# A change to a kernel

A Trainium2 kernel in raw Bass. Each change is traced through the code before it is run; then its result is given, and at the end why.

## The inputs

From the reference program:

~~~python
kernel_name = 'mk_gps_d1_gnn_r8_8db45e'
~~~

The reference program's inputs, by name, type and shape:

~~~text
x: float32 [6250, 512]
src: int32 [100000]
dst: int32 [100000]
L0_gnn_W: float32 [512, 512]
L0_gnn_a_src: float32 [512]
L0_gnn_a_dst: float32 [512]
L0_gnn_bias: float32 [512]
L0_mix_Wqkv: float32 [1536, 512]
L0_mix_temperature: float32 [8, 1, 1]
L0_mix_Wproj: float32 [512, 512]
L0_mix_bproj: float32 [512]
L0_ffn_router_w: float32 [512, 8]
L0_ffn_w1: float32 [8, 512, 256]
L0_ffn_b1: float32 [8, 256]
L0_ffn_w2: float32 [8, 256, 512]
L0_ffn_b2: float32 [8, 512]
L0_ffn_gamma: float32 [8, 512]
L0_ffn_beta: float32 [8, 512]
~~~

## The kernel

This version passes the check below. Parts that the changes do not touch are left out, as marked.

~~~python
from contextlib import ExitStack
import numpy as np
import concourse.bass as bass
from concourse import mybir
F32 = mybir.dt.float32
BF16 = mybir.dt.bfloat16
I32 = mybir.dt.int32
U32 = mybir.dt.uint32
ALU = mybir.AluOpType
ACT = mybir.ActivationFunctionType
AX = mybir.AxisListType
ds = bass.ds
P = 128
N, D, E = 6250, 512, 100000
NT = -(-N // P)
NP = NT * P
LT = 8
ET = 784
EP = ET * P
GT = -(-E // P)
assert GT <= ET and ET % LT == 0
KC = D // P
# ... lines 23 to 29 left out
NO_NODE = 9999
LC = ET // LT
# ... lines 32 to 34 left out
NB = 7
BT = ET // NB
# ... lines 37 to 94 left out
    with eng.Fori(0, n // 2) as i:
        yield 2 * i + 1, 1, i, (2 * i, 0, i)
        yield 2 * i + 2, 0, i + 1, (2 * i + 1, 1, i)
def lagged(eng, n, depth, last=1, r=2):
    at = lambda tau: tuple((tau - k, (tau - k) % r, (tau - k) // r) if 0 <= tau - k < n else None for k in range(depth + 1))
    lo = depth + (n - last - depth) % r
    for tau in range(lo):
        yield at(tau)
    with eng.Fori(0, (n - last - lo) // r) as i:
        for q in range(r):
            yield tuple((r * i + (lo + q - k), (lo + q - k) % r, i + (lo + q - k) // r) for k in range(depth + 1))
    for tau in range(n - last, n + depth):
        yield at(tau)
class Steps:
    def __init__(self, eng, sem, k):
        self.eng, self.sem, self.k, self.base, self.n = eng, sem, k, 0, 0
    def round(self, r):
        assert self.n in (0, self.k), (self.n, self.k)
        self.base, self.n = r * self.k, 0
    def done(self, ins):
        self.n += 1
        ins.then_inc(self.sem, 1)
    def settle(self):
        self.eng.wait_ge(self.sem, self.base + self.n)
def gps_layer(nc, a, out):
    _, at = const_layout()
    dram = lambda name, shape, dt=F32: nc.dram_tensor(name, shape, dt).ap()
    h_rows = dram("h_rows", [NP, D])
    src_lo = dram("src_lo", [EP], BF16)
    ranges_d = dram("ranges_d", [NT, 2], I32)
    ends_d = dram("ends_d", [NP, 2])
    starts_d = dram("starts_d", [EP + NP, 2])
    alpha_d = dram("alpha_d", [EP])
    xf_rows = dram("xf_rows", [NP + 2 * P, D + NE])
    with ExitStack() as whole:
        def sem(name):
            return whole.enter_context(nc.semaphore(name))
        def sb(scope, name, shape, dt=F32):
            return scope.enter_context(nc.sbuf_tensor(name, shape, dt))
        def psum(scope, name, shape=(P, D), dt=F32):
            return scope.enter_context(nc.psum_tensor(name, list(shape), dt))
        held = {}
        def hold(eng, s, value):
            name = str(eng.engine)
            if name not in held:
                held[name] = sem(f"held_{len(held)}")
            eng.wait_ge(s, value)
            eng.sem_inc(held[name], 1)
        cst = sb(whole, "cst", list(a["consts"].shape))
        C = {n: cst[:, lo:hi] for n, (lo, hi) in at.items()}
        router = sb(whole, "router", [P, KC, NE])
        logits = sb(whole, "logits", [P, NT, NE])
        graph = whole.enter_context(ExitStack())
        qT = sb(graph, "qT", [P, KC, NP])
        src_col = sb(graph, "src_col", [P, ET], I32)
        dst_col = sb(graph, "dst_col", [P, ET])
        w_col = sb(graph, "w_col", [P, ET])
        k_head = sb(graph, "k_head", [P, KC, NH])
        fold_w = sb(graph, "fold_w", [P, KC, D])
        pbias = sb(graph, "pbias", [P, D])
        mean_all, rstd_all = (sb(graph, n, [P, NT]) for n in ("mean_all", "rstd_all"))
        ranges = sb(graph, "ranges", [1, NT * 2], I32)
        used_by = sb(graph, "used_by", [1, FREED], I32)
        with ExitStack() as sc:
            wqkv = sb(sc, "wqkv", [P, KC, 3 * D])
            temp = sb(sc, "temp", [P, KC])
            hi_col = sb(sc, "hi_col", [P, ET])
            es_lin = sb(sc, "es_lin", [P, ET])
            dst_row = sb(sc, "dst_row", [P, ET + 2], I32)
            at_dst = sb(sc, "at_dst", [P, ET, 2])
            ends = sb(sc, "ends", [P, NT, 2])
            hT = [sb(sc, f"hxnT{s}", [P, KC, P]) for s in (0, 1)]
            kb = [sb(sc, f"kb{s}", [P, D]) for s in (0, 1)]
            k_sum = sb(sc, "k_sum", [P, D])
            zb = sb(sc, "zb16", [1, D], BF16)
            ks_sb = sb(sc, "ks_sb", [P, KC])
            tile_at = sb(sc, "tile_at", [P, NT])
            tile_i, spot_i = (sb(sc, n, [P, NT], I32) for n in ("tile_i", "spot_i"))
            found = sb(sc, "found", [P, NT, 2])
            spot = sb(sc, "spot", [P, NT])
# ... lines 175 to 180 stand in the diff
            ps = ExitStack()
            w_nat = qT[:, 0, 0:KC * D].rearrange("p (c d) -> p c d", c=KC)
            dst_i, src_row = (qT[:, 1, k * ET:(k + 1) * ET].bitcast(I32) for k in (0, 1))
            last_bc = qT[0:NT, 1, 2 * ET:3 * ET].bitcast(I32)
            rtmp = qT[0:NT, 1, 3 * ET:5 * ET].rearrange("p (k e) -> p k e", k=2)
            lin_i = qT[0:LC, 2, 0:LT * P].bitcast(I32)
            lin_lo = qT[0:LC, 2, LT * P:2 * LT * P].bitcast(BF16)[:, 0:LT * P]
            avec = qT[:, 3, 0:2 * KC].rearrange("p (c o) -> p c o", c=KC)
            nothing = qT[:, 2, 2 * LT * P:2 * LT * P + 2 * ET]
            last_i = qT[0:BT, 3, 16:16 + NB].bitcast(I32)
            parts_i = qT[0:BT, 3, 32:32 + 2 * NB].bitcast(I32).rearrange("p (k b) -> p k b", k=2)
            parts = qT[0:BT, 3, 64:64 + 2 * NB].rearrange("p (k b) -> p k b", k=2)
            by_lo = qT[0:BT, 3, 128:128 + NB * P].rearrange("p (b k) -> p b k", b=NB)
            by_hi = qT[0:BT, 3, 1152:1152 + NB * NT].rearrange("p (b k) -> p b k", b=NB)
# ... lines 195 to 205 stand in the diff
                off_ps = psum(ps, "off_ps")
                use_ps = psum(ps, "use_ps")
                tally_ps, before_ps, all_ps = (psum(ps, n) for n in ("tally_ps", "before_ps", "all_ps"))
                zero_out = sem("zero_out")
                tally_done = sem("tally_done")
                nothing_ready, tallied = sem("nothing_ready"), sem("tallied")
                u_done = sem("u_done")
# ... lines 213 to 233 stand in the diff
                        nc.gpsimd.memset(nothing, 0.0).then_inc(nothing_ready, 1)
# ... lines 235 to 246 stand in the diff
                        last.then_inc(tally_done, 1)
# ... lines 248 to 253 stand in the diff
                        pe.wait_ge(ints, 17)
                        nc.tensor.matmul(use_ps[0:1, 0:FREED], rout[:, 6:7], rtmp[:, 0, 0:FREED], start=True, stop=True).then_inc(tri, 1)
                    @block.vector
# ... lines 257 to 263 stand in the diff
                        count.done(nc.vector.tensor_copy(parts, parts_i))
                        count.settle()
                        for k, hot, width in ((0, by_lo, P), (1, by_hi, NT)):
# ... lines 267 to 272 stand in the diff
                        step.done(nc.vector.tensor_scalar(src_row[:], src_row[:], P.bit_length() - 1, None, ALU.arith_shift_right))
                        step.done(nc.vector.tensor_copy(dst_col[:], dst_i[:]))
                        dve.wait_ge(tally_done, 1)
                        count.done(nc.vector.tensor_copy(tally, tally_ps[:, 0:NT]))
                        assert count.n == 5
                        base = C["tile_base"][0:NT, :]
                        for k in (0, 1):
                            step.done(nc.vector.tensor_scalar(rtmp[:, k, :], last_bc[:], base, float(k * P), ALU.subtract, ALU.is_lt))
                        step.settle()
                        step.done(nc.vector.tensor_copy(hi_col[:], src_row[:]))
                        dve.wait_ge(tally_done, 3)
                        count.done(nc.vector.tensor_tensor_scan(upto, C["ones_row"][:, 0:NT], all_ps[:, 0:NT], 0.0, ALU.mult, ALU.add))
                        count.settle()
                        count.done(nc.vector.tensor_tensor(upto, upto, all_ps[:, 0:NT], ALU.subtract))
                        count.settle()
                        count.done(nc.vector.tensor_tensor(upto, upto, before_ps[:, 0:NT], ALU.add))
                        count.settle()
                        count.done(nc.vector.tensor_scalar(tile_at[:], upto, float(ET - 1), None, ALU.min))
                        nc.vector.tensor_scalar(tile_i[:], upto, float(ET - 1), None, ALU.min)
                        nc.vector.tensor_scalar(prev_i[:], dst_row[:, 0:1], 0, None, ALU.max)
                        count.settle()
                        step.done(nc.vector.tensor_reduce(rout[:, 0:2], rtmp[:], AX.X, ALU.add))
                        step.settle()
                        step.done(nc.vector.tensor_scalar(rout[:, 4:6], rout[:, 0:2], float(ET - 2 * VT), None, ALU.min))
                        step.settle()
                        step.done(nc.vector.scalar_tensor_tensor(rout[:, 2:3], rout[:, 1:2], float(VT), rout[:, 4:5],
                                                                 ALU.add, ALU.subtract))
                        step.settle()
                        step.done(nc.vector.tensor_scalar(rout[:, 2:3], rout[:, 2:3], 1.0 / VT, 0.5 / VT - 0.5, ALU.mult, ALU.add))
                        step.settle()
                        step.done(nc.vector.tensor_copy(rout_i[:, 3:4], rout[:, 2:3]))
                        step.settle()
                        step.done(nc.vector.tensor_copy(rout[:, 2:3], rout_i[:, 3:4]))
                        step.settle()
                        step.done(nc.vector.tensor_scalar(rout[:, 3:4], rout[:, 2:3], 2.0, None, ALU.max))
                        assert step.n == 14
                        step.settle()
                        step.done(nc.vector.scalar_tensor_tensor(rout[:, 6:7], rout[:, 3:4], float(VT), rout[:, 5:6], ALU.mult, ALU.subtract))
                        step.done(nc.vector.tensor_scalar(rtmp[:, 0, 0:FREED], C["freed"][0:NT, :], rout[:, 5:6], None, ALU.is_ge))
                        step.settle()
                        step.done(nc.vector.tensor_tensor(rout[:, 6:7], rout[:, 6:7], rout[:, 4:5], ALU.add))
                        assert step.n == 17
                        dve.wait_ge(tri, 1)
                        nc.vector.scalar_tensor_tensor(rout_i[:, 0:1], rout[:, 3:4], float(1 << AT_BITS), rout[:, 4:5], ALU.mult, ALU.add)
                        step.done(nc.vector.tensor_copy(rout_i[:, 1:2], off_ps[0:NT, 0:1]))
                        dve.wait_ge(u_done, 1)
                        dve.wait_ge(nothing_ready, 2)
                        nc.vector.tensor_copy(u[:, :, 0:2], u_ps[:, 0:2 * KC].rearrange("p (c o) -> p c o", c=KC)).then_inc(ints, 1)
                        dve.wait_ge(tri, 2)
                        nc.vector.scalar_tensor_tensor(used_by[:], use_ps[0:1, 0:FREED], float(1 + VT), C["freed"][0:1, :], ALU.add, ALU.add).then_inc(ints, 1)
            with ExitStack() as nm:
                XR = 4
                front_sems = []
                def psem(name):
                    front_sems.append(sc.enter_context(nc.semaphore(name)))
                    return front_sems[-1]
                hb = kb
                gbias = w_col[:, 0:D]
                xb = [sb(nm, f"xb{s}", [P, D]) for s in range(XR)]
                bn, mv, sd = ([sb(nm, f"{n}{s}", [P, w]) for s in range(XR)] for n, w in (("bn", 6), ("mv", 2), ("sd", 2)))
                xn = [sb(nm, f"xn{s}", [P, D]) for s in range(XR)]
                e_rows = [sb(nm, f"e_rows{s}", [P, P]) for s in (0, 1)]
                near = [es_lin[:, s * P:(s + 1) * P].bitcast(I32) for s in range(XR)]
                sides = es_lin[:, XR * P:(XR + 2) * P].rearrange("p (k e) -> p k e", k=2)
                T_ps, h_ps, e_ps, turn_ps = ([psum(nm, f"{n}{s}") for s in (0, 1)] for n in ("T_ps", "h_ps", "e_ps", "e_turn_ps"))
                near_in = [sem(f"near_in{s}") for s in range(XR)]
                x_in = [psem(f"x_in{s}") for s in range(XR)]
                h_out = [psem(f"h_out{s}") for s in (0, 1)]
                g_in = psem("g_in")
                bn_ready, mv_ready, rstd_ready, xn_ready, T_done, xnT_ready, xnT_kept, e_done, e_held, turn_done, e_kept, h_done, hb_ready = (psem("n_" + n) for n in (
                    "bn_ready", "mv_ready", "rstd_ready", "xn_ready", "T_done", "xnT_ready", "xnT_kept", "e_done", "e_held", "turn_done", "e_kept", "h_done", "hb_ready"))
                sides_ready, searched = psem("n_sides_ready"), psem("n_searched")
                with nc.Block() as block:
                    @block.sync
                    def _(sp):
                        sp.sem_inc(xn_ready, XR)
                        for s in (0, 1):
                            sp.sem_inc(h_out[s], 16)
                        for now, _, _, _, _, _, back6 in lagged(sp, NT, 6, 1, XR):
                            if now:
# ... lines 353 to 359 stand in the diff
                                sp.wait_ge(hb_ready, t + 3)
# ... lines 361 to 366 stand in the diff
                            s = t % XR
                            if t >= XR:
                                pool.wait_ge(searched, t - XR + 1)
                            nc.gpsimd.indirect_dma_start(near[s], None, a["dst_tiles"], bass.IndirectOffsetOnAxis(ap=tile_i[:, t:t + 1], axis=0)).then_inc(near_in[s], 16)
                            pool.wait_ge(mv_ready, t + 1)
                            pool.wait_ge(xn_ready, t + 1)
                            nc.gpsimd.tensor_tensor(sd[s][:, 0:1], mv[s][:, 1:2], C["ln_eps"], ALU.add).then_inc(rstd_ready, 1)
                            nc.gpsimd.tensor_copy(mean_all[:, t:t + 1], mv[s][:, 0:1]).then_inc(rstd_ready, 1)
                            pool.wait_ge(rstd_ready, 3 * t + 2)
                            nc.gpsimd.tensor_tensor(rstd_all[:, t:t + 1], sd[s][:, 0:1], C["minus_half"], ALU.pow).then_inc(rstd_ready, 1)
                    @block.vector
                    def _(dve):
                        dve.sem_inc(T_done, XR)
                        dve.sem_inc(hb_ready, 2)
                        for now, back, _, back3 in lagged(dve, NT, 3, 1, XR):
                            if now:
                                t, s, i = now
                                dve.wait_ge(xn_ready, t + 1)
                                dve.wait_ge(x_in[s], 16 * i + 16)
                                nc.vector.bn_stats(bn[s][:], xb[s][:]).then_inc(bn_ready, 1)
                                hold(dve, bn_ready, t + 1)
                                nc.vector.bn_aggr(mv[s][:], bn[s][:]).then_inc(mv_ready, 1)
                                dve.wait_ge(near_in[s], 16 * i + 16)
                                hold(dve, searched, t)
                                nc.vector.tensor_scalar(sides[:, 0, :], near[s], C["node_id"][:, ds(t, 1)], None, ALU.is_lt).then_inc(sides_ready, 1)
                                nc.vector.tensor_scalar(sides[:, 1, :], near[s], C["node_id"][:, ds(t, 1)], None, ALU.is_equal).then_inc(sides_ready, 1)
                            if back:
                                t, s, i = back
                                dve.wait_ge(T_done, t + 1)
                                dve.wait_ge(rstd_ready, 3 * t + 3)
                                nc.vector.tensor_scalar(xn[s][:], xb[s][:], mean_all[:, ds(t, 1)], rstd_all[:, ds(t, 1)],
                                                        ALU.subtract, ALU.mult).then_inc(xn_ready, 1)
                            if now:
                                t, s, i = now
                                hold(dve, sides_ready, 2 * t + 2)
                                nc.vector.tensor_reduce(found[:, ds(t, 1), :].rearrange("p o k -> p (o k)"), sides, AX.X, ALU.add).then_inc(searched, 1)
                            if back3:
                                t, s, i = back3
                                if isinstance(t, int) and t == 0:
                                    dve.wait_ge(g_in, 16)
                                dve.wait_ge(h_done, t + 3)
                                dve.wait_ge(h_out[s % 2], 32 * i + 16 * (s // 2) + 16)
                                nc.vector.tensor_tensor(hb[s % 2][:], h_ps[s % 2][:], gbias, ALU.add).then_inc(hb_ready, 1)
                    @block.tensor
                    def _(pe):
                        for now, back, back2 in lagged(pe, NT, 2, 1, XR):
                            if now:
                                t, s, i = now
                                pe.wait_ge(xn_ready, t + 1 + XR)
                                pe.wait_ge(xnT_ready, t + 1)
                                for c in range(KC):
                                    last = nc.tensor.transpose(T_ps[s % 2][:, c * P:(c + 1) * P], xn[s][:, c * P:(c + 1) * P], C["ident"])
                                last.then_inc(T_done, 1)
                            if back:
                                t, s, i = back
                                pe.wait_ge(xnT_ready, t + 3)
                                pe.wait_ge(e_held, t + 1)
                                for c in range(KC):
# ... lines 425 to 430 stand in the diff
                            if back2:
                                t, s, i = back2
                                pe.wait_ge(e_held, t + 3)
                                pe.wait_ge(e_kept, t + 1)
                                nc.tensor.matmul(turn_ps[s % 2][:, 0:2], e_rows[s % 2][:], C["end_of_row"], start=True, stop=True).then_inc(turn_done, 1)
                    @block.scalar
                    def _(act):
                        for one in (xnT_ready, xnT_kept, e_held, turn_done, e_kept, h_done):
                            act.sem_inc(one, 2)
                        for now, back, back2 in lagged(act, NT, 2, 1, XR):
                            if now:
                                t, s, i = now
                                act.wait_ge(T_done, t + 1 + XR)
                                act.wait_ge(xnT_kept, t + 1)
                                act.wait_ge(h_done, t + 1)
                                nc.scalar.copy(hT[s % 2][:].rearrange("p c k -> p (c k)"), T_ps[s % 2][:]).then_inc(xnT_ready, 1)
                                hold(act, xnT_ready, t + 3)
                                nc.scalar.copy(qT[:, :, ds(t * P, P)], hT[s % 2][:]).then_inc(xnT_kept, 1)
                            if back:
                                t, s, i = back
                                act.wait_ge(e_done, t + 1)
                                act.wait_ge(turn_done, t + 1)
                                nc.scalar.copy(e_rows[s % 2][:], e_ps[s % 2][:, 0:P]).then_inc(e_held, 1)
                            if back2:
                                t, s, i = back2
                                hold(act, turn_done, t + 3)
                                nc.scalar.copy(ends[:, ds(t, 1), :], turn_ps[s % 2][:, 0:2].unsqueeze(1)).then_inc(e_kept, 1)
                        act.wait_ge(e_kept, NT + 2)
                        act.wait_ge(xnT_kept, NT + 2)
            def node_ranges(eng):
                second = []
                def load(t, n):
                    _, found = nc.values_load_multi_w_load_instructions(ranges[:, ds(2 * t, n + 1)], [eng.engine], min_val=0, max_val=max(ET // VT + 1 << AT_BITS, NT * ET),
                                                                        skip_runtime_bounds_check_because="the setup stage clamps each part before it writes it")
                    pairs, visits_to = [], eng.snap(found[1] & 0xFFFF)
                    for k in range(n):
                        first = nc.s_assert_within(eng.snap(found[2 * k] & ((1 << AT_BITS) - 1)), 0, ET - 2 * VT,
                                                   skip_runtime_bounds_check_because="the setup stage takes the minimum with ET - 2 * VT")
                        stop = eng.snap((visits_to + (found[2 * k] >> AT_BITS)) & 0xFFFF)
                        pairs.append((first, visits_to, stop))
                        visits_to = stop
                    return pairs
                def of(t):
                    if second:
                        return second.pop()
                    both = load(t, 1 if isinstance(t, int) else 2)
                    second.extend(both[1:])
                    return both[0]
                return of
            def tile_of(eng, first, start):
                offset = eng.snap(first - start * VT)
                return lambda v: nc.s_assert_within(eng.snap((v * VT + offset) & ((1 << AT_BITS) - 1)), 0, ET - VT,
                                                    skip_runtime_bounds_check_because="a node tile's visits end at most two edge tiles behind the last that is full")
            normed = [fold_w[:, s, :] for s in (0, 1)]
            rest = [fold_w[:, 2 + s, :] for s in (0, 1)]
            wproj, by_dim = wqkv[:, :, 0:D], wqkv[:, :, D:2 * D]
            abT, apart = (kb[b][:].rearrange("p (c k) -> p c k", c=KC) for b in (0, 1))
            pj.close()
            with ExitStack() as pj:
                lo_row = [sb(pj, f"lo_row{s}", [P, LT * P], BF16) for s in range(4)]
                hot = [sb(pj, f"hot{s}", [P, LT * P], BF16) for s in (0, 1)]
                es_part = sb(pj, "es_part", [P, 3, NT], BF16)
                es_left = sb(pj, "es_left", [P, 2, NT])
                mask, prod = ([sb(pj, f"{n}{s}", [P, LT, NT]) for s in (0, 1)] for n in ("mask", "prod"))
            with ExitStack() as sf:
                same, pen = (sb(sf, n, [P, ET + 1]) for n in ("same", "pen"))
                score, own_score, fore, back_to = (sb(sf, n, [P, ET]) for n in ("score", "own_score", "fore", "back_to"))
                through, outer = sb(sf, "through", [P, 2]), sb(sf, "outer", [P, 2])
                through_row, pen_row, line = sb(sf, "through_row", [1, 2, P]), sb(sf, "pen_row", [1, 2, P]), sb(sf, "line", [1, 2, P + 2])
                tile_rows = sb(sf, "tile_rows", [BT, NB, P])
                n_ps = [psum(sf, f"n_ps{c}") for c in range(KC)]
                k_ps, q_ps = (psum(sf, n) for n in ("k_ps", "q_ps"))
                row_ps = [psum(sf, f"row_ps{s}") for s in (0, 1)]
                line_ps, turn_ps = row_ps
                lo_in = [psem(f"lo_in{s}") for s in range(4)]
                ends_out, split = psem("ends_out"), psem("k_split")
                edges_in, starts_out, alpha_out, alpha_in = (sem(n) for n in ("edges_in", "starts_out", "alpha_out", "alpha_in"))
                apart_ready, hot_ready, rows_done, rows_free, mask_ready, cols_ready, hot_odd = (psem("k_" + n) for n in (
                    "apart", "hot_ready", "rows_done", "rows_free", "mask_ready", "cols_ready", "hot_odd"))
                xnT_ready, k_done, q_done, kb_ready, q_ready, n_done, ks_added, zeroed = (psem("p_" + n) for n in (
# ... lines 511 to 518 left out
                with nc.Block() as block:
                    @block.sync
                    def _(sp):
                        def load(c, b):
                            sp.dma_start(lo_row[b][:], src_lo[ds(c * (LT * P), LT * P)].partition_broadcast(P)).then_inc(lo_in[b], 16)
# ... lines 524 to 534 left out
                        sp.dma_start(pbias[:], a["pbias"].partition_broadcast(P)).then_inc(pb_in, 16)
# ... lines 536 to 564 left out
                    def _(act):
# ... lines 566 to 579 left out
                        for t, s, i, part, step in parted(act, (LOOKED, EXP_AT)):
# ... lines 581 to 592 left out
                            if not isinstance(t, int):
# ... lines 594 to 606 left out
                        for c in range(KC):
                            nc.scalar.activation(apart[:, c, :], k_ps[:, c * P:(c + 1) * P], ACT.Copy, scale=temp[:, c:c + 1]).then_inc(scaled, 1)
# ... lines 609 to 616 left out
                    def _(pe):
# ... lines 618 to 653 left out
                        for t, s, i, part, step in parted(pe, tuple(crossing)):
# ... lines 655 to 659 left out
                            for c in range(KC):
                                last = nc.tensor.matmul(k_ps[:], hT[s][:, c, :], wqkv[:, c, D:2 * D], start=(c == 0), stop=(c == KC - 1))
# ... lines 662 to 665 left out
                            for j in range(KC):
                                for c in range(KC):
                                    last = nc.tensor.matmul(q_ps[:, j * P:(j + 1) * P], wqkv[:, c, j * P:(j + 1) * P], hT[s][:, c, :],
# ... lines 669 to 685 left out
                        for c in range(KC):
                            cs = slice(c * P, (c + 1) * P)
                            for k in range(KC):
                                last = nc.tensor.matmul(k_ps[:, cs], wqkv[:, k, 2 * D + c * P:2 * D + (c + 1) * P], by_dim[:, k, cs],
# ... lines 690 to 696 left out
                    def _(dve):
# ... lines 698 to 766 left out
                        def flags():
                            then(V.tensor_copy(pen[:, 0:ET + 1], dst_row[:, 0:ET + 1]))
                            then(V.tensor_tensor(same[:], dst_row[:, 1:ET + 2], pen[:], ALU.is_equal))
                            then(V.tensor_tensor(outer[:, 0:1], dst_row[:, 1:2], dst_row[:, ET:ET + 1], ALU.is_equal))
# ... lines 771 to 847 left out
        with ExitStack() as ag:
# ... lines 849 to 864 left out
            row_in = [sem(f"row_in{j}") for j in range(ROWS)]
            own_in, x2_out, xf_out = ([sem(f"{n}{s}") for s in (0, 1)] for n in ("own_in", "x2_out", "xf_out"))
            part_step = sem("a_part_step")
            window_ready, router_in, landed = (sem("a_" + n) for n in ("window_ready", "router_in", "landed"))
            w_ready, row_used, summed, half_summed, total_ready = (sem("a_" + n) for n in (
                "w_ready", "row_used", "summed", "half_summed", "total_ready"))
            den_done, cap_ready, turned, inv_ready, wide_ready, spread_done, qd_ready, y_done, s_done = (sem("a_" + n) for n in (
                "den_done", "cap_ready", "turned", "inv_ready", "wide_ready", "spread_done", "qd_ready", "y_done", "s_done"))
            rs_step, mixed_ready, part_ready, elu_step, x2_step, x2_ready = (sem("a_" + n) for n in (
                "rs_step", "mixed_ready", "part_ready", "elu_step", "x2_step", "x2_ready"))
            bn_ready, mv_ready, var_ready, rstd_ready, nm_ready, xf_ready, T_done, xfT_ready, l_done, l_copied = (sem("a_" + n) for n in (
                "bn_ready", "mv_ready", "var_ready", "rstd_ready", "nm_ready", "xf_ready", "T_done", "xfT_ready", "l_done", "l_copied"))
            with nc.Block() as block:
# ... lines 878 to 884 left out
                def _(pool):
                    free_at = []
                    for n in range(ET):
# ... lines 888 to 895 left out
                        nc.gpsimd.indirect_dma_start(G[:, n % ROWS, :], None, h_rows, bass.IndirectOffsetOnAxis(ap=src_col[:, n:n + 1], axis=0)).then_inc(row_in[n % ROWS], 16)
                @block.scalar
                def _(act):
# ... lines 899 to 905 left out
                    for now, back, back2, back3, back4, back5, back6 in lagged(act, NT, 6, 3):
# ... lines 907 to 945 left out
                        if now:
                            t, s, i = now
                            if not isinstance(t, int) or t < NT - 2:
# ... lines 949 to 953 left out
                def _(pe):
# ... lines 955 to 990 left out
                    for now, back, _, _, back4, back5 in lagged(pe, NT, 5, 4):
# ... lines 992 to 998 left out
                        if now:
                            t, s, i = now
                            if not isinstance(t, int) or t < NT - 1:
                                spread(t + 1, 1 - s)
                            if not isinstance(t, int) or t < NT - 3:
                                turn(t + 3)
                            if not isinstance(t, int) or t < NT - 4:
# ... lines 1006 to 1031 left out
                def _(dve):
# ... lines 1033 to 1057 left out
                    def inverses(t):
                        dve.wait_ge(turned, t + 2)
                        dve.wait_ge(den_done, min(t + 2, NT) if isinstance(t, int) else t + 2)
# ... lines 1061 to 1066 left out
                    def visit(v, at_tile, opens):
                        for j in range(VT):
# ... lines 1069 to 1071 left out
                            nc.vector.tensor_scalar(W[:, j, :], window[:], dst_col[:, ds(at_tile + j, 1)], w_col[:, ds(at_tile + j, 1)],
# ... lines 1073 to 1083 left out
                    for now, back, back2, back3 in lagged(dve, NT, 3, 3):
                        if now:
# ... lines 1086 to 1091 left out
                            if not isinstance(t, int) or t < NT - 2:
                                inverses(t + 2)
                            if not isinstance(t, int) or t < NT - 3:
# ... lines 1095 to 1145 left out
        with ExitStack() as ex:
# ... lines 1147 to 1152 left out
            token_of = sb(ex, "token_of", [P, P], I32)
            PK = 8
            packs = -(-(ST + LEAD) // PK) + 1
            expert_pack = sb(ex, "expert_pack", [1, packs], I32)
            opens_pack = sb(ex, "opens_pack", [1, packs], I32)
            weights_in = sem("expert_weights_in")
            with ExitStack() as ro:
# ... lines 1160 to 1165 left out
                filled, filled_i = sb(ro, "filled", [P, NE]), sb(ro, "filled_i", [P, NE], I32)
                start = sb(ro, "start_of", [P, NE])
                slot_f, listed_i, part_i = sb(ro, "slot_f", [P, 2, NT]), sb(ro, "listed_i", [P, 2, NT], I32), sb(ro, "part_i", [P, 2, NT], I32)
# ... lines 1169 to 1181 left out
                weight_ready, nobody_ready, kept = sem("r_weight_ready"), sem("r_nobody_ready"), sem("r_kept")
                r_step, dif_ready, exp_ready, picks_ready, picks_counted, lo_ready, hi_ready, row_named, tile_named, hot_used = (
                    sem("r_" + n) for n in ("step", "dif_ready", "exp_ready", "picks_ready", "picks_counted", "lo_ready", "hi_ready", "row_named",
                                            "tile_named", "hot_used"))
                with nc.Block() as block:
# ... lines 1187 to 1196 left out
                    def _(pool):
                        nc.gpsimd.memset(nobody[:], 0.0).then_inc(nobody_ready, 1)
                        for dst, src in ((w1[:], a["w1"]), (w2[:], a["w2"]), (b1[:], a["b1"]), (b2[:], a["b2"].partition_broadcast(P)),
                                         (gamma[:], a["gamma"].partition_broadcast(P)), (beta[:], a["beta"].partition_broadcast(P))):
                            nc.gpsimd.dma_start(dst, src).then_inc(weights_in, 16)
# ... lines 1202 to 1225 left out
                        nc.tensor.matmul(ahead_ps[:, 0:NT * NE], C["before"], flat(picked_by[:]), start=True, stop=True)
# ... lines 1227 to 1332 left out
            with ExitStack() as ep:
# ... lines 1334 to 1337 left out
                idx_get, idx_add = ring(2, "idx_get", [P, IG], I32), ring(2, "idx_add", [P, IG], I32)
# ... lines 1339 to 1343 left out
                rows_in = [sem(f"xs_in{s}") for s in range(R8)]
                get_in, add_in, y_out = ([sem(f"{n}{s}") for s in (0, 1)] for n in ("get_in", "add_in", "y_out"))
                (w1_ready, T_done, T_ready, hid_done, hid_ready, o_done, z0_ready, z_ready, zbn_ready, zmv_ready,
                 zvar_ready, zsd_ready, zrn_ready, zn_ready, zg_ready, y_ready) = (sem("e_" + n) for n in (
# ... lines 1348 to 1352 left out
                def with_experts(eng, steps):
                    assert (ST - 1) % R8 == 0 and R8 == PK
                    found = None
                    for n, lags in enumerate(steps):
                        k = next(k for k, one in enumerate(lags) if one)
                        tau = lags[k][0] + k
                        if n % PK == 0:
                            j = tau // PK if isinstance(tau, int) else lags[k][2] + (lags[k][1] + k) // PK
# ... lines 1361 to 1366 left out
                def with_openings(eng, steps):
                    found = None
                    for n, lags in enumerate(steps):
                        k = next(k for k, one in enumerate(lags) if one)
                        tau = lags[k][0] + k
                        if n % PK == 0:
                            j = tau // PK if isinstance(tau, int) else lags[k][2] + (lags[k][1] + k) // PK
                            if not isinstance(j, int) or j > 0:
# ... lines 1375 to 1381 left out
                with nc.Block() as block:
                    @block.sync
                    def _(sp):
                        for now, _, back2, *_ in lagged(sp, -(-ST // IG), 4):
                            if now:
                                g, s, i = now
                                if not isinstance(g, int) or g >= 2:
                                    for b in range(s * IG, s * IG + IG):
                                        hold(sp, rows_in[b], 16 * i)
                                n = min(IG, ST - g * IG) if isinstance(g, int) else IG
                                sp.dma_start(idx_get[s][:, 0:n], token_of[:, ds(g * IG, n)]).then_inc(get_in[s], 16)
                            if back2:
                                g, s, i = back2
                                if not isinstance(g, int) or g >= 2:
                                    hold(sp, y_out[1], g * (8 * IG) - 8 * IG)
                                n = min(IG, ST - g * IG) if isinstance(g, int) else IG
                                sp.dma_start(idx_add[s][:, 0:n], token_of[:, ds(g * IG, n)]).then_inc(add_in[s], 16)
                    @block.gpsimd
                    def _(pool):
                        pool.wait_ge(weights_in, 16 * 6)
                        for opens_expert, (now, _, _, _, _, _, _, _, _, _, _, back11) in with_openings(pool, written_out(ST, 11, R8)):
                            if back11:
                                t, b, i = back11
                                s, i2 = halves(b, i)
                                if not isinstance(t, int) or t >= 4:
# ... lines 1407 to 1498 left out
                    def _(dve):
# ... lines 1500 to 1504 left out
                        for expert, (_, _, back2, back3, _, back5) in with_experts(dve, written_out(ST, 5, R8)):
# ... lines 1506 to 1524 left out
                            if back5:
# ... lines 1526 to 1528 left out
                                if not isinstance(t, int) or t >= 2:
# ... lines 1530 to 1554 left out
def lay_out(inputs):
# ... lines 1556 to 1558 left out
    src, dst = pad(f("src"), EP, 0), pad(f("dst"), EP, NO_NODE)
    around = np.concatenate([np.full(1, -1, dst.dtype), pad(f("dst"), EP, NP - 1), np.full(1, -1, dst.dtype)])
    temp = f("L0_mix_temperature").reshape(KC, 2)
    return {
        "consts": const_layout()[0],
        "x": pad(f("x"), NP, 0),
        "src_col": np.ascontiguousarray(src.reshape(ET, P).T), "dst_col": np.ascontiguousarray(dst.reshape(ET, P).T),
        "src_row": src.reshape(P, ET), "src_lin": np.ascontiguousarray(src.reshape(P, ET).T).reshape(LC, LT * P),
        "dst_row": np.stack([around[r * ET:r * ET + ET + 2] for r in range(P)]), "dst_last": np.ascontiguousarray(dst.reshape(ET, P)[:, P - 1]),
        "last_col": np.ascontiguousarray(dst.reshape(NB, BT, P)[:, :, P - 1].T), "dst_tiles": dst.reshape(ET, P),
        "wg": rows(f("L0_gnn_W").T), "w_nat": rows(f("L0_gnn_W")),
        "avec": rows(np.stack([f("L0_gnn_a_src"), f("L0_gnn_a_dst")], 1)),
        "gbias": f("L0_gnn_bias"), "pbias": f("L0_mix_bproj"),
        "wqkv": rows(f("L0_mix_Wqkv").T), "wproj": rows(f("L0_mix_Wproj").T),
        "temp": np.ascontiguousarray(np.repeat(temp, 64, axis=1).T),
# ... lines 1574 to 1588 left out
~~~

## The check

Each version is built for the chip and then run in the instruction-level simulator with its race detector on. The run must end, and the outputs must be finite and agree with the reference within bounds. A version can fail by a data race, a semaphore race, a deadlock, NaN or inf, wrong values, a read of memory that it has not written, or a refusal by the build. The simulator fills memory that was never written with NaN and refuses most reads of bytes that still belong to an earlier tile. The race detector takes semaphore waits and drains, with what follows from them, as order. Queue order serves between TensorE's matmuls and transposes, except in the row-tile case below; on another engine it does not order a compute instruction's write after an earlier compute instruction's read, whatever the distance. It also counts as data races, when nothing orders them, two engines on one PSUM bank and 32-partition quadrant, reads included; two matmuls from different row tiles of one tiling mode into one bank and quadrant; and two Pool instructions in which different Q7 cores both read or both write the same 16 partitions, the cores being counted from each operand's start partition. A wait on an engine's compute instruction covers its earlier compute instructions. Most reads of SBUF or PSUM bytes last written under another tensor's name are refused, padding included.

## Change 1, to the kernel above

~~~diff
--- before.py
+++ after.py
@@ -175,6 +175,8 @@
             prev_i = sb(sc, "prev_i", [P, 1], I32)
             prev = sb(sc, "prev", [P, 2])
             wproj_in = sem("wproj_in")
+            rout_i = sb(sc, "rout_i", [NT, 4], I32)
+            u_in, wg_in, wqkv_in, r_saved, r_loaded = (sem(n) for n in ("u_in", "wg_in", "wqkv_in", "range_saved", "range_loaded"))
             pj = ExitStack()
             u = sb(pj, "u", [P, KC, 32])
             wg = sb(pj, "wg", [P, KC, D])
@@ -195,11 +197,9 @@
             tally = qT[:, 3, 1536:1536 + NT]
             upto = qT[:, 3, 1600:1600 + NT]
             rout = sb(ps, "rout", [NT, 8])
-            rout_i = sb(ps, "rout_i", [NT, 4], I32)
             loaded = sem("setup_loaded")
             ints = sem("setup_ints")
             saved = sem("setup_saved")
-            r_loaded = sem("range_loaded")
             tri = sem("range_offsets")
             with ps:
                 u_ps = psum(ps, "u_ps")
@@ -213,21 +213,19 @@
                 with nc.Block() as block:
                     @block.sync
                     def _(sp):
-                        for dst, src in ((cst[:], a["consts"]), (wg[:], a["wg"]), (w_nat[:], a["w_nat"]),
-                                         (wqkv[:], a["wqkv"]), (avec[:], a["avec"]),
-                                         (temp[:], a["temp"]), (src_col[:], a["src_col"]),
-                                         (dst_i[:], a["dst_col"]), (lin_i[:], a["src_lin"]), (src_row[:], a["src_row"]),
-                                         (dst_row[:], a["dst_row"]), (last_i, a["last_col"]), (last_bc[:], a["dst_last"].partition_broadcast(NT))):
+                        for dst, src in ((last_i, a["last_col"]), (cst[:], a["consts"]), (lin_i[:], a["src_lin"]), (src_row[:], a["src_row"]), (dst_i[:], a["dst_col"]),
+                                         (dst_row[:], a["dst_row"]), (last_bc[:], a["dst_last"].partition_broadcast(NT))):
                             sp.dma_start(dst, src).then_inc(loaded, 16)
+                        sp.dma_start(avec[:], a["avec"]).then_inc(u_in, 16)
+                        sp.dma_start(w_nat[:], a["w_nat"]).then_inc(u_in, 16)
+                        sp.dma_start(wg[:], a["wg"]).then_inc(wg_in, 16)
                         sp.wait_ge(nothing_ready, 1)
                         sp.dma_start(starts_d[0:EP, :].rearrange("(p e) k -> p (e k)", p=P), nothing).then_inc(zero_out, 16)
+                        for dst, src in ((temp[:], a["temp"]), (src_col[:], a["src_col"]), (wqkv[:], a["wqkv"])):
+                            sp.dma_start(dst, src).then_inc(wqkv_in, 16)
                         sp.wait_ge(ints, 2)
                         sp.dma_start(src_lo.rearrange("(p c) -> p c", p=LC), lin_lo[:]).then_inc(saved, 16)
-                        sp.wait_ge(ints, 18)
-                        sp.dma_start(ranges_d, rout_i[:, 0:2]).then_inc(saved, 16)
-                        sp.wait_ge(saved, 32)
-                        sp.dma_start(ranges[:], ranges_d.rearrange("(o t) c -> o (t c)", o=1)).then_inc(r_loaded, 16)
-                        sp.wait_ge(r_loaded, 16)
+                        sp.wait_ge(saved, 16)
                         sp.wait_ge(zero_out, 16)
                     @block.gpsimd
                     def _(pool):
@@ -235,12 +233,6 @@
                         nc.gpsimd.memset(u[:], 0.0).then_inc(nothing_ready, 1)
                     @block.tensor
                     def _(pe):
-                        pe.wait_ge(loaded, 208)
-                        for k in range(KC):
-                            for j in range(KC):
-                                last = nc.tensor.matmul(u_ps[:, 2 * k:2 * k + 2], w_nat[:, j, k * P:(k + 1) * P],
-                                                        avec[:, j, :], start=(j == 0), stop=(j == KC - 1))
-                        last.then_inc(u_done, 1)
                         pe.wait_ge(tallied, 4)
                         for b in range(NB):
                             last = nc.tensor.matmul(tally_ps[:, 0:NT], by_lo[:, b, :], by_hi[:, b, :], start=(b == 0), stop=(b == NB - 1))
@@ -248,6 +240,12 @@
                         pe.wait_ge(tallied, 5)
                         nc.tensor.matmul(before_ps[:, 0:NT], C["before"], tally, start=True, stop=True).then_inc(tally_done, 1)
                         nc.tensor.matmul(all_ps[:, 0:NT], C["ones_row"], tally, start=True, stop=True).then_inc(tally_done, 1)
+                        pe.wait_ge(u_in, 32)
+                        for k in range(KC):
+                            for j in range(KC):
+                                last = nc.tensor.matmul(u_ps[:, 2 * k:2 * k + 2], w_nat[:, j, k * P:(k + 1) * P],
+                                                        avec[:, j, :], start=(j == 0), stop=(j == KC - 1))
+                        last.then_inc(u_done, 1)
                         pe.wait_ge(ints, 14)
                         nc.tensor.matmul(off_ps[0:NT, 0:1], C["before"][0:NT, 0:NT], rout[:, 3:4],
                                          start=True, stop=True).then_inc(tri, 1)
@@ -257,7 +255,7 @@
                     def _(dve):
                         step = Steps(dve, ints, 0)
                         count = Steps(dve, tallied, 0)
-                        dve.wait_ge(loaded, 208)
+                        dve.wait_ge(loaded, 32)
                         nc.vector.tensor_scalar(parts_i[:, 0, :], last_i, P - 1, None, ALU.bitwise_and)
                         count.done(nc.vector.tensor_scalar(parts_i[:, 1, :], last_i, P.bit_length() - 1, None, ALU.arith_shift_right))
                         count.settle()
@@ -267,6 +265,7 @@
                             count.done(nc.vector.tensor_tensor(hot, parts[:, k, :].unsqueeze(2).broadcast_to([BT, NB, width]),
                                                                C["iota_row"][0:BT, 0:width].unsqueeze(1).broadcast_to([BT, NB, width]), ALU.is_equal))
                         assert count.n == 4
+                        dve.wait_ge(loaded, 112)
                         step.done(nc.vector.tensor_scalar(lin_i[:], lin_i[:], P - 1, None, ALU.bitwise_and))
                         step.settle()
                         step.done(nc.vector.tensor_copy(lin_lo[:], lin_i[:]))
@@ -353,7 +352,11 @@
                                 t, s, i = now
                                 sp.wait_ge(xn_ready, t + 1)
                                 sp.dma_start(xb[s][:], a["x"][ds(t * P, P), :]).then_inc(x_in[s], 16)
+                                if isinstance(t, int) and t == XR + 1:
+                                    sp.wait_ge(r_saved, 16)
+                                    sp.dma_start(ranges[:], ranges_d.rearrange("(o t) c -> o (t c)", o=1)).then_inc(r_loaded, 16)
                                 if isinstance(t, int) and t == XR - 1:
+                                    sp.dma_start(ranges_d, rout_i[:, 0:2]).then_inc(r_saved, 16)
                                     sp.dma_start(gbias, a["gbias"].partition_broadcast(P)).then_inc(g_in, 16)
                             if back6:
                                 t, s, i = back6
@@ -361,6 +364,8 @@
                                 sp.dma_start(h_rows[ds(t * P, P), :], hb[s % 2][:]).then_inc(h_out[s % 2], 16)
                         for s in (0, 1):
                             sp.wait_ge(h_out[s], 16 * (len(range(s, NT, 2)) + 1))
+                        sp.wait_ge(r_loaded, 16)
+                        sp.wait_ge(wqkv_in, 48)
                     @block.gpsimd
                     def _(pool):
                         for t in range(NT):
@@ -425,6 +430,8 @@
                                     last = nc.tensor.matmul(e_ps[s % 2][c * 32:(c + 1) * 32, 0:P], u[:, c, :], hT[s % 2][:, c, :], start=True, stop=True)
                                 last.then_inc(e_done, 1)
                                 pe.wait_ge(hb_ready, t + 1)
+                                if isinstance(t, int) and t == 0:
+                                    pe.wait_ge(wg_in, 16)
                                 for c in range(KC):
                                     last = nc.tensor.matmul(h_ps[s % 2][:], hT[s % 2][:, c, :], wg[:, c, :], start=(c == 0), stop=(c == KC - 1))
                                 last.then_inc(h_done, 1)
~~~

### Trace

1. The diff, in order.
 - Scope `sc`: `rout_i` moves here from `ps`. `u_in, wg_in, wqkv_in, r_saved, r_loaded` are made with `sem`.
 - SP list: `loaded` now covers 7 loads instead of 13, with `last_i` and `cst` first. `avec` and `w_nat` go on `u_in`, `wg` on `wg_in`, and `temp, src_col, wqkv` on `wqkv_in`. The `ranges_d` store and the `ranges` load leave the block.
 - PE: the `u_ps` matmuls move behind the tally matmuls and wait on `u_in` 32.
 - DVE: the first wait drops from `loaded` 208 to 32, and a wait for 112 appears after `count.n == 4`.
 - Next block, SP: `rout_i` is stored at t = 3 and `ranges` is loaded at t = 5, with final waits for `r_loaded` and `wqkv_in`.
 - Next block, PE: `wg_in` 16 is awaited at t = 0.

2. Move of `rout_i`. Does the late store still read its bytes under its own name? The allocation is now in `sc`, which encloses both blocks. DVE writes `rout_i[:, 0:1]` and `rout_i[:, 1:2]` in the setup block, and the store takes columns 0:2 in the next block. Both columns have a writer, and the block boundary stands between. The growth is 16 bytes per partition at a wider scope. Closed.

3. Range store and load. `lagged(sp, NT, 6, 1, XR)` with NT = 49 gives lo = 6 + (49 - 1 - 6) % 4 = 8, so t = 0..7 are Python ints. At t = 3 the `ranges_d` store adds 16 to `r_saved`. At t = 5 SP waits for `r_saved` 16 and then loads `ranges`. Each semaphore has one DMA and is awaited at its full count. `r_loaded` 16 is awaited before the block ends, ahead of the printed readers in `node_ranges`. The DRAM read after write has its completion wait, as the Trainium skill page "DMA: Bandwidth & Descriptors" demands.

4. Late weights. `wqkv_in` gets 3 x 16 = 48 and is awaited only at 48, so any completion order meets the wait with all three landed. The destinations are `temp`, `src_col` and `wqkv`. The printed work of the setup and `nm` blocks reads none of them; the K and Q matmuls on `wqkv` come in a later block. `wg` lives in `pj`, which closes after the `nm` block. Its first read is at `back` t = 0, emitted statically at tau = 1, directly behind `pe.wait_ge(wg_in, 16)`, and that semaphore has one DMA. These accesses are ordered.

5. Moved `u_ps` matmuls. `w_nat` is `qT[:, 0, 0:2048]` and `avec` is `qT[:, 3, 0:8]`; they are two DMAs on `u_in`, awaited at 32 of 32. Could the move make a cycle? PE needs `tallied` 4, then `tallied` 5, then `u_in`. DVE reaches `tallied` 5 after `tally_done` 1, and its step 14 needs only `tally_done` 3, never `u_done`. PE then gets `ints` 14 and raises `tri` to 1. DVE waits for `u_done` only after `tri` 1, and PE issued the `u_ps` group before that. No cycle. `u_ps` is its own PSUM tensor, and DVE reads it after `u_done`.

6. SP waits. `sp.wait_ge(nothing_ready, 1)` rests on the Pool memset alone. `ints` 2 needs DVE past `loaded` 112, and all seven of those loads are issued earlier on SP. `saved` now has a single DMA and is awaited at 16. No hang appears. The removed `ints` 18 wait went with the moved store, and the block end now separates the writes from it.

7. DVE start. The lines are `dve.wait_ge(loaded, 32)` and then `nc.vector.tensor_scalar(parts_i[:, 0, :], last_i, ...)`. Who increments `loaded`? Seven loads do: `last_i`, `cst`, `lin_i`, `src_row`, `dst_i`, `dst_row`, `last_bc`, each `.then_inc(loaded, 16)`. SP issues all seven with no wait between them, so the total is 112. Does 32 mean that `last_i` and `cst` have landed?
 - `last_i` has BT = 784 / 7 = 112 partitions of 28 bytes, while `cst` is a wider constant table on 128 partitions.
 - The Trainium skill page "DMA: Bandwidth & Descriptors" states that completion is not FIFO per issuing engine, and that where DMAs in flight share one semaphore, increments of a later one can fill the count for an earlier one.
 - One admissible case: `last_i` gives 16 and `lin_i` gives 16, so the count is 32 with `cst` incomplete. `C["iota_row"]` is then read too early. Another: early increments of `lin_i` and `dst_i` help fill the 32 while `last_i` is still moving.

8. Is there another line that fixes which increments come first? Between the SP `dma_start` calls of that loop there is no `wait_ge`, and issue order on SP is not completion order. The new `dve.wait_ge(loaded, 112)` is sound because it takes the full sum, but it stands behind the reads of `last_i` and `C["iota_row"]`. `count.settle()` orders DVE's own work only. The threshold of 32 can therefore be met by different increments, and nothing closes it.

9. Does PE inherit the same weakness? It reads `C["before"]` after `tallied` 5. The fifth count increment is issued after the wait for 112, so `cst` is covered there. The `by_lo`/`by_hi` matmuls depend only on DVE results built under the weak wait. The exposure is confined to the first DVE instructions.

10. Weighing. Steps 2 to 6 leave the remaining moves ordered. The fault is the partial wait on `loaded`, which is structural and present on every schedule: 32 of a possible 112 from seven unordered DMAs. The same place also implies unordered reads of `last_i` and `cst`, but the ambiguous wait comes before those reads in DVE's stream. The forecast is a semaphore race at that wait, with a data race on the same loads as the lesser alternative.

Verdict before the run: it fails with a semaphore race (chance of passing: 10 in 100).

### Result

The version failed with a semaphore race.

~~~text
SemaphoreRace: DVE (I-112) waits for semaphore $106 setup_loaded >= 32, which can be met by SP (I-52) (incremented it to 16), SP (I-53) (incremented it to 32) and also by SP (I-57) (incremented it to 96), SP (I-58) (incremented it to 112): on hardware the wait may pass after either.
~~~

## Trying a fix

Steps 7 and 8 found this fault. DVE (I-112) is the wait for `setup_loaded` at 32; SP (I-52) and (I-53), the first two loads, reach 16 and 32, but SP (I-57) and (I-58), reaching 96 and 112, can fill the count too. `last_i` and `cst` need a count that no other load in flight can fill.

~~~diff
--- before.py
+++ after.py
@@ -214,5 +214,7 @@
                     @block.sync
                     def _(sp):
-                        for dst, src in ((last_i, a["last_col"]), (cst[:], a["consts"]), (lin_i[:], a["src_lin"]), (src_row[:], a["src_row"]), (dst_i[:], a["dst_col"]),
+                        for dst, src in ((last_i, a["last_col"]), (cst[:], a["consts"])):
+                            sp.dma_start(dst, src).then_inc(saved, 16)
+                        for dst, src in ((lin_i[:], a["src_lin"]), (src_row[:], a["src_row"]), (dst_i[:], a["dst_col"]),
                                          (dst_row[:], a["dst_row"]), (last_bc[:], a["dst_last"].partition_broadcast(NT))):
                             sp.dma_start(dst, src).then_inc(loaded, 16)
@@ -226,5 +228,5 @@
                         sp.wait_ge(ints, 2)
                         sp.dma_start(src_lo.rearrange("(p c) -> p c", p=LC), lin_lo[:]).then_inc(saved, 16)
-                        sp.wait_ge(saved, 16)
+                        sp.wait_ge(saved, 48)
                         sp.wait_ge(zero_out, 16)
                     @block.gpsimd
@@ -256,5 +258,5 @@
                         step = Steps(dve, ints, 0)
                         count = Steps(dve, tallied, 0)
-                        dve.wait_ge(loaded, 32)
+                        dve.wait_ge(saved, 32)
                         nc.vector.tensor_scalar(parts_i[:, 0, :], last_i, P - 1, None, ALU.bitwise_and)
                         count.done(nc.vector.tensor_scalar(parts_i[:, 1, :], last_i, P.bit_length() - 1, None, ALU.arith_shift_right))
@@ -266,5 +268,5 @@
                                                                C["iota_row"][0:BT, 0:width].unsqueeze(1).broadcast_to([BT, NB, width]), ALU.is_equal))
                         assert count.n == 4
-                        dve.wait_ge(loaded, 112)
+                        dve.wait_ge(loaded, 80)
                         step.done(nc.vector.tensor_scalar(lin_i[:], lin_i[:], P - 1, None, ALU.bitwise_and))
                         step.settle()
~~~

Only `last_i` and `cst` can bring `saved` to 32 before DVE passes. The `src_lo` store adds its 16 after SP's wait for `ints` 2, which DVE raises behind that wait, so it cannot stand in for a load; SP ends on 48. The other five loads total 80 on `loaded`. No semaphore or memory is added. The remaining risk is a hidden race in the moved range or weight loads, which trace steps 3 and 4 found ordered. Chance of passing: 88 in 100.

The patched version passed the check.

The run confirms that the patched version passes the check; it was not run on a chip. The patch cures the fault: each wait on the early loads now asks for a sum that no other increment can fill before it passes. It adds no order beyond that and keeps all of the change. What it gives up is one purpose per semaphore, since `saved` now counts two loads and a store. The printed code shows no other place to mend.

## Why change 1 failed

The deciding rule is in the Trainium skill's page "DMA: Bandwidth & Descriptors": completion is not FIFO per issuing engine, and DMAs in flight that share a semaphore can fill each other's count.

Before the change one semaphore served too, but its waits asked for 208 = 13 x 16, the whole sum.

By that page a chip is exposed too: `last_i` or `C["iota_row"]` could be read stale. Not run on a chip.

The trace in hindsight. The forecast before the first run was right. Step 7 decided it, and step 8 confirmed that nothing between the `dma_start` calls fixes their order. Recounted, these numbers hold: 7 x 16 = 112, lo = 6 + 42 % 4 = 8, `wqkv_in` 3 x 16 = 48, `last_i` 784 / 7 = 112 partitions of 28 bytes. The pass of the patched version, which keeps the moved range store, the late weights and the reordered `u_ps` matmuls, bears out for this check what steps 2 to 6 found of them.

To carry over. When a wait counts only some of the DMAs on a shared semaphore, look at each increment that it does not count. That increment is safe when it is ordered after the wait, as the `src_lo` store is in the patch, or after the increments that the wait counts; ordered after neither, it can fill the count, and the wait does not tell which loads have landed.
